# A change to a kernel

A Trainium2 kernel in raw Bass. Each change is traced through the code before it is run; then its result is given, and at the end why.

## The inputs

The reference program's inputs, by name, type and shape:

~~~text
x: float32 [6250, 128]
src: int32 [200000]
dst: int32 [200000]
edge_type_2: int32 [200000]
edge_type_64: int32 [200000]
edge_weight: float32 [200000]
L0_gnn_W_self: float32 [128, 128]
L0_gnn_b_self: float32 [128]
L0_gnn_W_msg: float32 [128, 128]
L0_gnn_b_msg: float32 [128]
L0_gnn_rel_emb: float32 [64, 128]
L1_gnn_W0: float32 [128, 128]
L1_gnn_b0: float32 [128]
L1_gnn_W1: float32 [128, 128]
L1_gnn_b1: float32 [128]
L1_gnn_attention: float32 [2, 4, 32]
L1_gnn_scale: float32 [2, 4, 32]
L1_gnn_offset: float32 [2, 4, 32]
L2_gnn_W_data: float32 [128, 128]
L2_gnn_b_data: float32 [128]
L2_gnn_W_control: float32 [128, 128]
L2_gnn_b_control: float32 [128]
L2_gnn_W_self: float32 [128, 128]
L2_gnn_b_self: float32 [128]
L3_gnn_W: float32 [128, 128]
L3_gnn_b: float32 [128]
~~~

## The kernel

This version passes the check below. Parts that the changes do not touch are left out, as marked.

~~~python
import concourse.bass as bass
from concourse import mybir
from contextlib import ExitStack
from collections import namedtuple
P = 128
ALU = mybir.AluOpType
ACT = mybir.ActivationFunctionType
AX = mybir.AxisListType
F32 = mybir.dt.float32
F32R = mybir.dt.float32r
BF16 = mybir.dt.bfloat16
I32 = mybir.dt.int32
# ... lines 13 to 25 left out
TOP, TOP_SHIFT = 4, 2
DIG, DIG_SHIFT, DIG_RECIP = 14, 16, 4682
Unit = namedtuple("Unit", "level d part npos ngrp nf w extra")
def gnn_four_layers_kernel(nc, t, out):
    N, D = t["x"].shape
    E = t["src"].shape[0]
    REL = t["L0_gnn_rel_emb"].shape[0]
    RSHIFT = 19
    RECIP = -(-(1 << RSHIFT) // (-(-N // P)))
    NT = -(-N // P)
# ... lines 36 to 41 left out
    ND1 = -(-NT // TOP)
    NX = NT + 1
    RC = NT * NX
    NOB = 56
    MOST = E
    assert D == P and N <= PAD and NT < 64 and COLS % PADS == 0 and REL == 64
    assert GROUPS == DIG * DIG == TOP * NT and -(-E // NOB) * NOB <= SLOTS
    edges_d = nc.dram_tensor("edges", (SLOTS, NF), BF16, kind="Internal").ap()
    QUARTERS = RING = 4
    LONGEST = max(NT * (r + 1) // QUARTERS - NT * r // QUARTERS for r in range(QUARTERS))
    tab_d = nc.dram_tensor("tables", (NX * QUARTERS, P, LONGEST * P), BF16, kind="Internal").ap()
    with ExitStack() as ctx:
        def sb(name, shape, dt, c=ctx):
            return c.enter_context(nc.sbuf_tensor(name, shape, dt))
        def sem(name, c=ctx):
            return c.enter_context(nc.semaphore(name))
# ... lines 58 to 63 left out
        def twice(ap, n):
            return ap.unsqueeze(2).broadcast_to([P, n, 2])
# ... lines 66 to 87 left out
        relw = sb("relw", [REL, P + 1], F32)
        B = sb("B", [P, NT, P], F32)
        terms_at = nc.sbuf_base
        SUMS_BYTES = -(-NT * XW * 4 // 32) * 32
        ROW = 2 * P + 2
        terms = sb("terms", [P, (SUMS_BYTES + NT * ROW * 4) // 2], BF16)
        X = terms[:, 0:NT * 3 * P].rearrange("p (t s d) -> p t s d", s=3, d=P)
        early = terms[:, NT * 3 * P:NT * 6 * P]
        A1 = terms[:, 0:NT * XW * 2].bitcast(F32).rearrange("p (t w) -> p t w", w=XW)
        Xr = nc.alloc_sbuf_tensor_at("Xr", [P, NT, ROW], F32R, offset=terms_at + SUMS_BYTES)
        deg_in = sb("deg_in", [P, NT], F32)
        rel_p = early[:, 0:2 * RC].rearrange("p (c b) -> p c b", b=2)
        spare = early[:, 2 * RC:]
        recs = sb("recs", [P, RC, REC // 4], F32)
        recs_h = recs[:, :, :].bitcast(BF16)
        recs_v = recs_h.rearrange("p c (k x) -> p c k x", k=2)
        edges = terms[:, 0:COLS * NF].rearrange("p (c f) -> p c f", f=NF)
        first = terms[:, COLS * NF:COLS * NF + ND1 * GROUPS * 8].rearrange("p (d f c) -> p d f c", c=GROUPS, f=8)
        with ExitStack() as c1:
            raw = recs[:, :, :].bitcast(I32).rearrange("p c w -> p (c w)")
            psrc, pdst, esrc, edst, ety2 = [raw[:, j * COLS:(j + 1) * COLS] for j in range(5)]
            ew = recs[:, :, :].rearrange("p c w -> p (c w)")[:, 5 * COLS:6 * COLS]
            iota_1 = sb("iota_1", [P, 16], BF16, c1)
            tri_b = sb("tri_b", [P, P], BF16, c1)
# ... lines 112 to 118 stand in the diff
            O = sb("O", [P, 2, 512], BF16, c1)
            R = sb("R", [P, 2, 512], BF16, c1)
            M = sb("M", [P, 512], BF16, c1)
            rank = sb("rank", [P, 2, 32], F32, c1)
            place = sb("place", [P, 2, 32, 2], BF16, c1)
            VO = sb("VO", [P, 2, 32 * 8 * DIG], BF16, c1)
            PM = sb("PM", [P, 2, 32, P], BF16, c1)
            ety64 = PM[:, :, :, :].rearrange("p h n w -> p (h n w)")[:, 0:2 * COLS].bitcast(I32)
            out_hot = sb("out_hot", [P, 2, 16, NTE + P + 2], BF16, c1)
            dego = sb("dego", [NT, P], F32, c1)
            degs = sb("degs", [P, NT], F32, c1)
            valid = sb("valid", [P, 2], F32, c1)
            total_of = sb("total_of", [P, 1], F32, c1)
            junk = out_hot[:, :, :, :].rearrange("p h n w -> p (h n w)")
            WT = sb("WT0", [P, 2, P], F32, c1)
            wnat = sb("wnat0", [P, 3, P], F32, c1)
            relT = sb("relT0", [P, REL], F32, c1)
            bias = sb("bias0", [P, 2, P], F32, c1)
            rel_r = sb("rel_r0", [REL, P], F32, c1)
            xT = sb("xT0", [P, P], F32, c1)
            msg = sb("msg0", [P, P], F32, c1)
            pR = [ps(f"pR{i}", [P, 512], c1) for i in range(2)]
            pV = [ps(f"pV{i}", [P, 512], c1) for i in range(2)]
            pD = ps("pD", [P, 512], c1)
            pL = ps("pL", [P, 3, P], c1)
# ... lines 144 to 153 stand in the diff
                if level == 2 and d == ND1 - 1:
                    w = 4
                if level == 3:
                    for j in range(min(TOP, NT - TOP * d)):
                        if j * NT // (2 * DIG) == part:
                            w, extra = 16, (TOP * d + j, j * NT // DIG % 2, j * NT % DIG)
                npos, ngrp, nf = ((8, 4, 8), (DIG, 2, 7), (DIG, 2, 6))[level - 1]
                return Unit(level, d, part, npos, ngrp, nf, w, extra)
            units = [unit_of(1, 0, n) for n in range(COLS // 32)]
            A_N = len(units)
            ready = {}
            for d in range(ND1 + 1):
                if d < ND1:
                    units += [unit_of(2, d, r) for r in range(DIG // 2)]
                    ready[d] = len(units)
                if d > 0:
                    units += [unit_of(3, d - 1, r) for r in range(DIG // 2 if d < ND1 else 2)]
            UN = len(units)
            phases = [(0, A_N), (A_N, UN)]
            done_with = {u.d: n + 1 for n, u in enumerate(units) if u.level == 3}
# ... lines 174 to 179 stand in the diff
            def fields_of(n):
                u = units[n]
                held = u.nf + (2 if u.level == 1 else 1)
                return V[:, n % 3, 0:u.npos * u.ngrp * held, :].rearrange("p (f c) b -> p f c b", f=held)
            with nc.Block() as block:
                full = E // COLS
                rest = E - full * COLS
                LOAD = 16 * (len(by_sixteens(full)) + (1 if rest else 0))
                XIN = 16 * (1 + len(by_sixteens(P - 1)))
                def load_edges(eng, tl, name, done):
                    for a, b in by_sixteens(full):
                        eng.dma_start(tl[a:b, 0:COLS], t[name][a * COLS:b * COLS].rearrange("(p c) -> p c", c=COLS)).then_inc(done, 16)
                    if rest:
                        eng.dma_start(tl[full:full + 1, 0:rest], t[name][full * COLS:E].rearrange("(p c) -> p c", p=1)).then_inc(done, 16)
                @block.sync
                def _(sp):
                    sp.wait_ge(pads, 5)
                    for tl, name, done in ((esrc, "src", ends[0]), (edst, "dst", ends[1])):
                        load_edges(sp, tl, name, done)
                    for j, w in enumerate(("L0_gnn_W_msg", "L0_gnn_W_self")):
                        sp.dma_start(wnat[:, j, :], t[w]).then_inc(s_load, 16)
                    sp.dma_start(wnat[0:REL, 2, :], t["L0_gnn_rel_emb"]).then_inc(s_load, 16)
# ... lines 202 to 213 left out
                def _(gp):
# ... lines 215 to 217 left out
                            base=PAD, channel_multiplier=0).then_inc(pads, 1)
                    gp.iota(iota_1[:, :], pattern=[[1, 16]], base=1, channel_multiplier=0,
                            allow_small_or_imprecise_dtypes=True).then_inc(consts, 1)
                    gp.iota(iota_b[:, :], pattern=[[1, 2 * P]], base=0, channel_multiplier=0,
                            allow_small_or_imprecise_dtypes=True).then_inc(consts, 1)
                    gp.memset(tri_b[:, :], 1.0).then_inc(tri_made, 1)
                    gp.wait_ge(tri_made, 1)
                    gp.affine_select(out=tri_b[:, :], in_=tri_b[:, :], compare_op=ALU.is_gt, fill=0.0,
                                     base=0, pattern=[[1, P]], channel_multiplier=-1).then_inc(consts, 1)
                    gp.memset(ones_b[:, :], 1.0).then_inc(consts, 1)
                    gp.memset(zero_b[:, :], 0.0).then_inc(consts, 1)
                    gp.memset(ident_f[:, :], 0.0).then_inc(tri_made, 1)
                    gp.wait_ge(tri_made, 2)
                    gp.affine_select(out=ident_f[:, :], in_=ident_f[:, :], compare_op=ALU.not_equal, fill=1.0,
                                     base=0, pattern=[[-1, P]], channel_multiplier=1).then_inc(consts, 1)
                    gp.wait_ge(consts, 6)
                    gp.memset(B[96:P, N - (P - 1) * NT:NT, :], 0.0).then_inc(s_pad, 1)
                    gp.wait_ge(s_pad, 1)
                    gp.memset(ones_f[:, :], 1.0).then_inc(consts, 1)
                    gp.iota(iota_f[:, :], pattern=[[1, P]], base=0, channel_multiplier=0,
                            allow_small_or_imprecise_dtypes=True).then_inc(consts, 1)
                    gp.memset(one_b[:, :], 1.0).then_inc(consts, 1)
# ... lines 240 to 256 stand in the diff
                    act.wait_ge(ends[0], LOAD)
                    act.wait_ge(ends[1], LOAD)
                    for tl, name in ((ew, "edge_weight"), (ety2, "edge_type_2"), (ety64, "edge_type_64")):
                        load_edges(act, tl, name, loads)
                    act.wait_ge(prep, 3)
                    act.activation(edges[:, :, F_SL], psrc, ACT.Copy, bias=1.0).then_inc(fields, 1)
                    act.activation(edges[:, :, F_TS], esrc, ACT.Copy).then_inc(fields, 1)
                    act.wait_ge(prep, 6)
                    act.activation(edges[:, :, F_DL], pdst, ACT.Copy, bias=1.0).then_inc(fields, 1)
                    act.activation(edges[:, :, F_TD], edst, ACT.Copy).then_inc(fields, 1)
                    act.wait_ge(prep, 11)
                    act.activation(edges[:, :, F_D1], psrc, ACT.Copy, bias=1.0).then_inc(fields, 1)
                    act.activation(edges[:, :, F_D2], pdst, ACT.Copy, bias=1.0).then_inc(fields, 1)
                    act.activation(edges[:, :, F_D3], edst, ACT.Copy, bias=1.0).then_inc(fields, 1)
                    def double(n):
                        u = units[n]
                        cols = u.npos * u.ngrp
                        if n >= 3:
                            act.wait_ge(s_val, n - 2)
                            act.wait_ge(s_outhot, 2 * min(n - 2, A_N))
                        if u.level == 1:
                            act.activation(fields_of(n), edges[:, u.part * 32:(u.part + 1) * 32, 0:10].rearrange("p c f -> p f c").unsqueeze(3).broadcast_to([P, 10, 32, 2]), ACT.Copy).then_inc(s_dup, 1)
                        elif u.level == 2:
                            act.wait_ge(s_ev, A_N)
                            held = first[:, u.d, :, :].rearrange("p f (a g) -> p (f a) g", g=DIG)[:, :, 2 * u.part:2 * u.part + 2]
                            act.activation(V[:, n % 3, 0:cols * 8, :].rearrange("p (a g) b -> p a g b", g=2), held.unsqueeze(3).broadcast_to([P, 8 * DIG, 2, 2]), ACT.Copy).then_inc(s_dup, 1)
                        else:
                            act.wait_ge(s_ev, ready[u.d])
                            held = second[:, u.d % 2, u.part, :, :, :].rearrange("p f a g -> p (f a g)")
                            act.activation(V[:, n % 3, 0:cols * 7, :], twice(held, cols * 7), ACT.Copy).then_inc(s_dup, 1)
                    def looked(n):
# ... lines 288 to 292 left out
                        act.activation(R[:, n % 2, 0:k], pR[n % 2][:, 0:k], ACT.Copy).then_inc(s_look, 1)
                    def paired(n):
# ... lines 295 to 299 left out
                        act.activation(place[:, n % 2, 0:cols, :], twice(rank[:, n % 2, 0:cols], cols), ACT.Copy).then_inc(s_pair, 1)
                    def evict(n):
                        u = units[n]
                        act.wait_ge(s_out, n + 1)
                        got = pV[n % 2][:, 0:u.ngrp * u.nf * u.w].rearrange("p (g f b) -> p g b f", f=u.nf, b=u.w)
                        if u.level == 1:
                            there = first[:, :, :, 4 * u.part:4 * u.part + 4]
                            act.activation(there, got[:, :, 0:ND1, :].rearrange("p g b f -> p b f g"), ACT.Copy).then_inc(s_ev, 1)
                        elif u.level == 2:
                            if u.d >= 2:
                                act.wait_ge(s_dup, done_with[u.d - 2])
                            for g in range(2):
                                there = second[:, u.d % 2, 0:u.w // 2, :, 2 * u.part + g, :]
                                ins = act.activation(there, got[:, g, :, :].rearrange("p (a b) f -> p a f b", b=2), ACT.Copy)
                            ins.then_inc(s_ev, 1)
                        else:
                            for g in range(2):
                                key = u.d * GROUPS + (2 * u.part + g) * DIG
                                end = min(key + DIG, BUCKETS)
                                turn = min(end, -(-key // NT) * NT) if key % NT else key
                                pieces = [(a, b, a - key) for a, b in ((key, turn), (turn, end)) if a < b]
                                pieces = [(a // NT * NX + a % NT, b - a, at) for a, b, at in pieces]
                                if u.extra is not None and u.extra[1] == g:
                                    pieces.append((u.extra[0] * NX + NT, 1, DIG))
                                for col, k, at in pieces:
                                    part = got[:, g, at:at + k, :]
# ... lines 326 to 331 stand in the diff
                        act.activation(relT[:, :], pW[:, 2 * P:2 * P + REL], ACT.Copy).then_inc(wt_made, 1)
                    act.wait_ge(prep, PREP)
                    act.wait_ge(fields, FIELDS)
                    for a, b in phases:
                        double(a)
                        double(a + 1)
                        looked(a)
                        for n in range(a, b):
                            paired(n)
                            if n > a:
                                evict(n - 1)
                            if n + 1 < b:
                                looked(n + 1)
                            i, sub = slot_of(n)
                            if sub == 1:
                                act.wait_ge(s_tp, i + 1)
                                if i >= 1:
                                    act.wait_ge(s_y, i)
                                act.activation(xT[:, :], pL[:, 0, :], ACT.Copy).then_inc(s_xt, 1)
                            if n + 2 < b:
                                double(n + 2)
                            if n == A_N - 8:
                                weights_turned()
# ... lines 355 to 361 stand in the diff
                        u = units[n]
                        row = u.ngrp * u.w
                        k = u.npos * row
                        pe.wait_ge(s_hot, n + 1)
                        if n >= 2:
                            pe.wait_ge(s_look, n - 1)
                        pe.matmul(pR[n % 2][:, 0:k], tri_b[:, :], O[:, n % 2, 0:k], start=True, stop=False, skip_group_check=True)
                        for j in range(u.npos - 1):
                            m = u.npos - 1 - j
                            mm = pe.matmul(pR[n % 2][:, (j + 1) * row:k].rearrange("p (m r) -> p m r", r=row), ones_b[:, :],
                                           O[:, n % 2, j * row:(j + 1) * row].unsqueeze(1).broadcast_to([P, m, row]), start=False, stop=m == 1, skip_group_check=True)
                        mm.then_inc(s_cnt, 1)
                    def route(n):
                        u = units[n]
                        row = u.nf * u.w
                        pe.wait_ge(s_val, n + 1)
                        pe.wait_ge(s_perm, n + 1)
                        if n >= 2:
                            pe.wait_ge(s_ev, n - 1)
                        values = VO[:, n % 2, 0:u.npos * u.ngrp * row].rearrange("p (f c b) -> p f c b", f=u.nf, b=u.w)
                        for g in range(u.ngrp):
                            for j in range(u.npos):
                                col = j * u.ngrp + g
# ... lines 385 to 387 left out
                    def sources(n):
                        for h in range(2):
                            pe.wait_ge(s_outhot, 2 * n + h + 1)
# ... lines 391 to 393 left out
                            mm.then_inc(s_outadd, 1)
                    pe.wait_ge(consts, 11)
                    for a, b in phases:
                        count(a)
                        for n in range(a, b):
                            if n + 1 < b:
                                count(n + 1)
                            if n == A_N - 10:
# ... lines 402 to 404 left out
                                pe.transpose(pW[:, 2 * P:2 * P + REL], wnat[0:REL, 2, :], ident_f[0:REL, 0:REL]).then_inc(turned, 1)
                            if n == A_N + 4:
                                pe.wait_ge(wt_made, 2)
                                pe.matmul(pW[0:REL, 0:P], relT[:, :], WT[:, 0, :], start=True, stop=True).then_inc(s_wt, 1)
                            i, sub = slot_of(n)
                            if sub == 0:
                                pe.wait_ge(s_xin, XIN)
                                pe.wait_ge(s_xt, i)
                                pe.transpose(pL[:, 0, :], B[:, i, :], ident_f[:, :]).then_inc(s_tp, 1)
                            if sub == 1:
                                pe.wait_ge(s_xt, i + 1)
                                if i >= 1:
                                    pe.wait_ge(s_lin, (i - 1) * LIN + 2)
                                for w in range(2):
                                    mm = pe.matmul(pL[:, 1 + w, :], xT[:, :], WT[:, w, :], start=True, stop=True)
                                mm.then_inc(s_y, 1)
                            if n == A_N + 20 + 8:
                                pe.wait_ge(s_deg, 1)
                                pe.transpose(pW[:, P:P + NT], dego[:, :], ident_f[0:NT, 0:NT]).then_inc(s_deg, 1)
# ... lines 424 to 426 left out
                    pe.wait_ge(s_valid, 2)
                    for k in range(2):
                        mm = pe.matmul(pD[:, 0:1], ones_f[:, :], valid[:, k:k + 1], start=k == 0, stop=k == 1)
                    mm.then_inc(s_total, 1)
                @block.vector
                def _(v):
# ... lines 433 to 440 left out
                    def place_and_tile(p, e):
                        link(v.tensor_scalar(p, e, float(RECIP), None, ALU.mult))
                        link(v.tensor_scalar(p, p, RSHIFT, None, ALU.logical_shift_right))
                        link(v.scalar_tensor_tensor(out=e, in0=p, scalar=-float(NT), in1=e, op0=ALU.mult, op1=ALU.add))
# ... lines 445 to 450 left out
                    link(v.scalar_tensor_tensor(out=esrc, in0=psrc, scalar=-float(TOP), in1=esrc, op0=ALU.mult, op1=ALU.add))
                    link(v.scalar_tensor_tensor(out=edst, in0=esrc, scalar=float(NT), in1=edst, op0=ALU.mult, op1=ALU.add))
                    link(v.tensor_scalar(pdst, edst, float(DIG_RECIP), None, ALU.mult))
                    v.tensor_scalar(pdst, pdst, DIG_SHIFT, None, ALU.logical_shift_right).then_inc(s_link, 1)
                    v.wait_ge(s_link, 1)
                    link(v.scalar_tensor_tensor(out=edst, in0=pdst, scalar=-float(DIG), in1=edst, op0=ALU.mult, op1=ALU.add))
# ... lines 457 to 461 left out
                    v.tensor_scalar(ety2, ety2, 0.0, float(REL), ALU.not_equal, ALU.mult).then_inc(s_link, 1)
                    v.tensor_scalar(ety64, ety64, 0.0, float(REL - 1), ALU.max, ALU.min).then_inc(s_link, 1)
                    v.wait_ge(s_link, 3)
# ... lines 465 to 467 left out
                    v.memset(relx[:, :, :], 0.0).then_inc(s_link, 1)
# ... lines 469 to 478 left out
                    def ranks(n):
# ... lines 480 to 494 left out
                        v.scalar_tensor_tensor(out=o[:, :, DIG], in0=r, scalar=float(P), in1=o[:, :, b], op0=ALU.is_ge, op1=ALU.mult).then_inc(s_more, 1)
                        v.wait_ge(s_more, mores[0])
                        v.scalar_tensor_tensor(out=r, in0=o[:, :, DIG], scalar=-float(P), in1=r, op0=ALU.mult, op1=ALU.add).then_inc(s_rank, 1)
                        v.tensor_tensor(o[:, :, b], o[:, :, b], o[:, :, DIG], ALU.subtract).then_inc(s_more, 1)
                        mores[0] += 1
                    def linear(n, step):
                        i, sub = slot_of(n)
                        after_last = sub == 0 and i >= 1 or (n == LIN_AT + 3 * NT)
                        if step == 0 and after_last:
                            i = (n - LIN_AT) // 3 - 1
                            v.wait_ge(s_lin, i * LIN + 6)
                            v.tensor_tensor(X[:, i, 2, :], msg[:, :], X[:, i, 1, :], ALU.subtract).then_inc(s_lin, 1)
# ... lines 507 to 510 left out
                        if step == 0:
                            v.wait_ge(s_y, i + 1)
                            if i >= 1:
                                v.wait_ge(s_lin, i * LIN)
                            v.tensor_tensor(msg[:, :], pL[:, 1, :], bias[:, 0, :], ALU.add).then_inc(s_lin, 1)
                            v.tensor_tensor(own_x, own_x, pL[:, 2, :], ALU.add).then_inc(s_lin, 1)
                        if step == 1:
                            if i == 0:
                                v.wait_ge(s_stored, 16)
                            v.wait_ge(s_lin, i * LIN + 2)
                            v.tensor_scalar(X[:, i, 0, :], msg[:, :], 1.0, None, ALU.mult).then_inc(s_lin, 1)
                        if step == 2:
                            v.wait_ge(s_lin, i * LIN + 3)
                            v.tensor_tensor(msg[:, :], msg[:, :], X[:, i, 0, :], ALU.subtract).then_inc(s_lin, 1)
                            v.tensor_tensor(own_x, own_x, bias[:, 1, :], ALU.add).then_inc(s_lin, 1)
                        if step == 3:
                            v.wait_ge(s_lin, i * LIN + 5)
                            v.tensor_scalar(X[:, i, 1, :], msg[:, :], 1.0, None, ALU.mult).then_inc(s_lin, 1)
                    def degrees(n):
                        if n == A_N + 20 + 4:
                            v.wait_ge(s_outadd, 2 * A_N)
                            v.tensor_copy(dego[:, :], pD[0:NT, 0:P]).then_inc(s_deg, 1)
                        if n == A_N + 20 + 11:
                            v.wait_ge(s_deg, 2)
                            v.tensor_scalar(degs[:, :], pW[:, P:P + NT], 1.0, None, ALU.add).then_inc(s_deg, 2)
                        if n == A_N + 20 + 18:
                            v.wait_ge(s_deg, 5)
                            v.reciprocal(deg_out[:, :], degs[:, :]).then_inc(s_deg, 1)
                    def relations(n):
                        steps = (lambda: v.tensor_copy(relw[:, 0:P], pW[0:REL, 0:P]),
                                 lambda: v.tensor_copy(relx[0:REL, 0, :], pW[0:REL, 0:P]),
                                 lambda: v.tensor_tensor(rel_r[:, :], pW[0:REL, 0:P], relx[0:REL, 0, :], ALU.subtract),
                                 lambda: v.tensor_copy(relx[0:REL, 1, :], rel_r[:, :]),
                                 lambda: v.tensor_tensor(relx[0:REL, 2, :], rel_r[:, :], relx[0:REL, 1, :], ALU.subtract))
                        k = n - (A_N + 8)
                        if 0 <= k < len(steps):
                            if k == 0:
                                v.wait_ge(s_wt, 1)
                            v.wait_ge(s_link, 4 + k)
                            steps[k]().then_inc(s_link, 1)
                    def counted(k, a, b):
                        v.scalar_tensor_tensor(out=junk[:, 0:b - a], in0=recs_v[:, a:b, 1, 0], scalar=0.0, in1=one_b[:, 0:1].broadcast_to([P, b - a]),
                                               op0=ALU.is_ge, op1=ALU.mult, accum_out=valid[:, k:k + 1]).then_inc(s_valid, 1)
                    def sources(n):
                        for h in range(2):
                            if n >= 1:
                                v.wait_ge(s_outadd, 2 * n + h - 1)
                            for at, w, field in ((0, NTE, F_TS), (NTE, P + 2, F_SL)):
# ... lines 559 to 564 stand in the diff
                        for n in range(a, b):
                            u = units[n]
                            cols = u.npos * u.ngrp
                            v.wait_ge(s_look, n + 1)
                            if n >= 1:
                                v.wait_ge(s_rank, n)
                            v.tensor_tensor(M[:, 0:cols * u.w], O[:, n % 2, 0:cols * u.w], R[:, n % 2, 0:cols * u.w], ALU.mult).then_inc(s_mul, 1)
                            linear(n, 0)
# ... lines 573 to 579 stand in the diff
                            if u.extra is not None:
                                v.wait_ge(s_more, mores[0])
                            pairs = fields_of(n)[:, 0:u.nf, :, :]
                            where = O[:, n % 2, 0:cols * u.w].rearrange("p (n a b) -> p n a b", b=2, a=u.w // 2)
                            v.tensor_tensor(VO[:, n % 2, 0:cols * u.nf * u.w].rearrange("p (f n a b) -> p f n a b", b=2, a=u.w // 2, f=u.nf),
                                            where.unsqueeze(1).broadcast_to([P, u.nf, cols, u.w // 2, 2]),
                                            pairs.unsqueeze(3).broadcast_to([P, u.nf, cols, u.w // 2, 2]), ALU.mult).then_inc(s_val, 1)
                            linear(n, 3)
                            degrees(n)
                            relations(n)
                            v.wait_ge(s_pair, n + 1)
                            equal(v, PM[:, n % 2, 0:cols, :], place[:, n % 2, 0:cols, :], cols, P).then_inc(s_perm, 1)
                            if n < A_N:
                                sources(n)
                            if n == done_with[ND1 - 3] + 3:
# ... lines 595 to 600 stand in the diff
                    v.tensor_scalar(total_of[:, :], pD[:, 0:1], float(SLOTS) - 0.5, None, ALU.is_lt).then_inc(s_total, 1)
                    v.wait_ge(s_total, 2)
                    v.tensor_scalar(shut[:, :], total_of[:, :], -4096.0, None, ALU.mult).then_inc(s_total, 1)
                    v.tensor_scalar(n_over[:, :], total_of[0:1, :], float(E), None, ALU.mult)
                    v.wait_ge(s_total, 3)
                    v.tensor_scalar(iota_own[:, :], iota_b[:, :], shut[:, 0:1], None, ALU.subtract)
        A = sb("A", [P, NT, XW], F32)
        sl_f = sb("sl_f", [P, RC], F32)
        DEPTH = 2
        NI = -(-E // NOB)
        NJ = NOB // (2 * PAIR)
        carved = [0]
        def carve(words):
            carved[0] += words
            return sl_f[:, carved[0] - words:carved[0]]
        over = carve(NOB * REC // 4)
        over_h = over.bitcast(BF16).rearrange("p (c h) -> p c h", h=REC // 2)
        over_v = over_h.rearrange("p c (k x) -> p c k x", k=2)
        over_in = carve(NOB * NF // 2)[0:1, :].bitcast(BF16).rearrange("p (c f) -> p c f", f=NF)
        over_sl = carve(NOB)
        over_rel = over_sl.bitcast(BF16).rearrange("p (c b) -> p c b", b=2)
        over_t = carve(NOB)
        tiles = sb("tiles", [1, NOB, 2], U8)
        G7 = max(d for d in range(1, 9) if NT % d == 0)
        NB = NT // G7
# ... lines 626 to 650 left out
        def aggregate_shared(mode, name, acc):
# ... lines 652 to 656 left out
            with ExitStack() as c:
# ... lines 658 to 672 left out
                with nc.Block() as block:
                    if mode == "relation":
                        @block.gpsimd
                        def _(gp):
                            gp.memset(acc[:, 0:NT // 2, :], 0.0).then_inc(s_clear, 1)
                    @block.vector
                    def _(v):
# ... lines 680 to 684 left out
                        def codes(o):
# ... lines 686 to 692 left out
                            kind = over_v[:, :, 1, 3]
# ... lines 694 to 699 left out
                            if mode == "relation":
                                link(v.tensor_scalar(over_t[:, :], kind, float(REL), -float(REL), ALU.is_ge, ALU.mult))
                                link(v.tensor_tensor(over_rel[:, :, :], twice(kind, NOB), twice(over_t[:, :], NOB), ALU.add))
                            else:
                                link(v.tensor_scalar(over_t[:, :], kind, float(REL), None, ALU.is_ge))
                                link(v.tensor_copy(kind, over_t[:, :]))
# ... lines 706 to 709 left out
                            if mode == "typed":
                                link(v.scalar_tensor_tensor(out=over_rel[:, :, :], in0=twice(kind, NOB), scalar=float(P), in1=osl,
# ... lines 712 to 771 left out
                    def _(act):
                        act.sem_inc(s_cs, DEPTH)
                        def evacuate(g, par):
                            act.wait_ge(s_c, g + 3)
                            act.wait_ge(s_o, g + 1)
                            act.activation(Cs[:, par, :, :], pC[par][:, :, :], ACT.Copy).then_inc(s_cs, 1)
# ... lines 778 to 795 left out
                    def _(pe):
# ... lines 797 to 857 left out
        def aggregate_own(mode, name, acc, k):
# ... lines 859 to 862 left out
            chunks = NT if by_source else NX
            TN = NX if by_source else NT
# ... lines 865 to 870 left out
            with ExitStack() as c:
                if mode == "weighted":
# ... lines 873 to 876 left out
                    wt = sl_f[:, 2 * room:2 * room + 6 * NX].bitcast(BF16).rearrange("p (h n s b) -> p h n s b", h=2, s=3, b=2)
# ... lines 878 to 900 left out
                rel_n = sb(f"rel_n{name}", [REL, P], F32, c) if mode == "relation" else None
# ... lines 902 to 939 left out
                s_total = sem(f"t_total{name}", c) if mode != "weighted" else None
# ... lines 941 to 952 left out
                s_bare, s_wt = [sem(f"{n}{name}", c) if k == 2 else None for n in ("t_bare", "t_wt")]
# ... lines 954 to 980 left out
                with nc.Block() as block:
                    @block.sync
                    def _(sp):
# ... lines 984 to 1020 left out
                    if k in (1, 2):
                        @block.gpsimd
                        def _(gp):
                            if mode == "weighted":
                                for i in range(NT):
                                    chunk = slice(i * NX, (i + 1) * NX)
                                    if i >= 2:
                                        gp.wait_ge(s_hot, (i - 1) * NQ)
                                    gp.tensor_copy(wt[:, i % 2, :, 0:2, :], recs_h[:, chunk, H_W:H_W + 2].unsqueeze(3).broadcast_to([P, NX, 2, 2]))
                                    gp.tensor_copy(wt[:, i % 2, :, 2, :], twice(recs_h[:, chunk, H_W2], NX)).then_inc(s_wt, 1)
# ... lines 1031 to 1037 left out
                    def _(v):
# ... lines 1039 to 1041 left out
                        def bare_of(Q):
# ... lines 1043 to 1046 left out
                            equal_both_own(v, bare[Q % 3][:, 0:n, :, :], places_of(i * NX + cut[q], n), n, P).then_inc(s_bare, 1)
                        def make(i, q):
# ... lines 1049 to 1057 left out
                            own = bass.DynSlice(cut[q] * NX + (b - 1 if b else NT), n, NX) if by_source else None
                            if mode == "weighted":
# ... lines 1060 to 1063 left out
                                v.wait_ge(s_wt, b + 1)
# ... lines 1065 to 1068 left out
                            elif mode == "plain":
                                ins = equal_both_own(v, places_hot[:, par, 0:n, :, :], places_of(b * NX + cut[q], n), n, P)
                            else:
                                equal(v, h2[:, par, 0:n, :], recs_h[:, own, H_DL:H_DL + 2], n, P, own=True)
                                if mode == "relation":
                                    equal(v, h3[:, par, 0:n, :], rel_p[:, own, :], n, 64, own=True)
# ... lines 1075 to 1078 left out
                        def halve(i):
                            summed(i)
                            if mode == "typed":
                                number = A1[:, tile_of(i), P:P + 1]
                                v.tensor_tensor(number, number, pO[i % SUMS][:, 2 * P:2 * P + 1], ALU.add)
                                v.tensor_reduce(total[:, 1, :], pO[i % SUMS][:, 0:2 * P].rearrange("p (s d) -> p d s", s=2), AX.X, ALU.add).then_inc(s_total, 1)
                            else:
                                if mode == "relation":
                                    v.wait_ge(s_taken, i + 1)
                                v.tensor_reduce(total[:, 0, :], pO[i % SUMS][:, 0:parts * P].rearrange("p (s d) -> p d s", s=parts), AX.X, ALU.add).then_inc(s_total, 1)
# ... lines 1089 to 1096 left out
                        def take(i):
# ... lines 1098 to 1101 left out
                            else:
                                if mode == "relation":
                                    v.wait_ge(s_relm, i + 1)
                                    v.wait_ge(s_total, 2 * i + 1)
                                    degree = acc[:, bass.ds(tile_of(i), 1), P]
                                    v.tensor_tensor(degree, degree, pE[:, P:P + 1], ALU.add)
                                    v.tensor_tensor(total[:, 0, :], total[:, 0, :], pE[:, 0:P], ALU.add).then_inc(s_total, 1)
                                    v.wait_ge(s_total, 2 * i + 2)
                                else:
                                    halve(i)
                                    v.wait_ge(s_total, i + 1)
# ... lines 1113 to 1143 left out
                        def recode():
                            sl = recs_h[:, :, H_SL:H_SL + 2]
                            if k in (2, 3):
                                v.wait_ge(s_hot, TN * NQ)
                                v.scalar_tensor_tensor(out=sl, in0=twice(recs_h[:, :, H_KIND], RC), scalar=float(P) if k == 2 else -float(P), in1=sl,
# ... lines 1149 to 1389 left out
                    def _(act):
                        act.sem_inc(s_cs, PRE)
                        if mode == "weighted":
                            act.activation(Xr[:, :, 2 * P:ROW], one_b[:, :].unsqueeze(1).broadcast_to([P, NT, ROW - 2 * P]), ACT.Copy)
                        def weights():
                            if nW:
                                act.wait_ge(s_written, 1)
                                act.activation(WT[:, :, :], pN[:, 0:nW, :], ACT.Copy).then_inc(s_read, 1)
                        def node(m, tl, q):
# ... lines 1399 to 1404 left out
                            def normal(dst, hf):
                                act.wait_ge(s_scaled, m + 1)
                                lo, hi = HALVES[hf]
                                for j in range(lo, hi):
                                    one = B[:, m * G7 + j, :]
                                    ins = act.activation(one if dst is None else dst[:, j, :], one, ACT.Identity, scale=sd[:, j:j + 1], bias=nb[:, j:j + 1])
                                if hf == 1:
                                    ins.then_inc(s_new, 1)
                            def turned(use, hf):
                                lo, hi = HALVES[hf]
                                act.wait_ge(s_written, pn(m, use + 1))
                                act.activation(xT[:, 0:hi - lo, :], pN[:, 0:hi - lo, :], ACT.Copy).then_inc(s_read, 1)
                            def keep():
                                act.wait_ge(s_new, m + 1)
                                act.activation(B[:, m * G7:(m + 1) * G7, :], W1[:, :, :], ACT.Copy)
# ... lines 1420 to 1439 left out
                            if k == 2:
# ... lines 1441 to 1451 left out
                                if (tl, q) == (3, 3):
                                    act.wait_ge(s_step, m * STEPS[k] + STEPS[k] - 1)
                                    act.activation(Xr[:, m * G7:(m + 1) * G7, 0:P], sqr, ACT.Copy)
                            if k == 3:
                                for u, (hf, source, slot) in enumerate(SPLIT):
# ... lines 1457 to 1459 left out
                                    if source == 0 and tl * NQ + q == slot + 3:
                                        act.wait_ge(s_written, pn(m, 2 * u + 2))
                                        act.activation(acc[:, m * G7 + lo:m * G7 + hi, 0:P], pN[:, 0:hi - lo, :], ACT.Copy).then_inc(s_read, 1)
# ... lines 1463 to 1469 left out
                                for use, at, hf in ((13, (5, 3), 0), (15, (6, 0), 1)):
                                    lo, hi = HALVES[hf]
                                    if (tl, q) == at:
                                        act.wait_ge(s_written, pn(m, use + 1))
                                        for j in range(lo, hi):
                                            ins = act.activation(acc[:, m * G7 + j, 0:P], pN[:, j - lo, :], ACT.Copy, scale=dg[:, j:j + 1])
# ... lines 1476 to 1481 left out
                        def batch(o, m):
                            for tl, i in turns(o):
                                for u in range(U):
                                    n = cut[u + 1] - cut[u]
                                    if mode == "typed":
# ... lines 1487 to 1489 left out
                                        act.activation(kept_r[:, u % 2, 0:n, :], kept[G % RING][:, 0:n, :], ACT.Copy).then_inc(s_kept, 1)
                                    act.wait_ge(s_c, i * U + u + 1 + PRE)
                                    act.wait_ge(s_o, i * U + u - 1 + PRE)
                                    if mode == "relation":
# ... lines 1494 to 1496 left out
                                        act.activation(stored(i, u, 0, n), pC[u % 2][:, 0:n, :], ACT.Copy).then_inc(s_cs, 1)
                                    else:
                                        act.activation(Cs[:, u % 2, 0:n, :], pC[u % 2][:, 0:n, :], ACT.Copy).then_inc(s_cs, 1)
# ... lines 1500 to 1505 left out
                        def relations_turned(i):
                            act.wait_ge(s_relt, i + 1)
                            act.activation(rel_n[:, :], pE[0:REL, 2 * P:3 * P], ACT.Copy).then_inc(s_reln, 1)
# ... lines 1509 to 1515 left out
                        for tl in range(G7):
                            for q in range(NQ):
                                node(NB - 1, tl, q)
                                for b, when in enumerate(((3, 0), (3, 1), (3, 4), (3, 7), (4, 2), (4, 5))):
                                    if k == 3 and (tl, q) == when:
                                        act.wait_ge(s_r, b + 1)
                                        act.activation(Xr[:, b * G7:(b + 1) * G7, 0:P], rests[b % RESTS], ACT.Copy).then_inc(s_x0, 1)
                    @block.tensor
                    def _(pe):
# ... lines 1525 to 1597 left out
                        def batch(o, m):
                            for tl, i in turns(o):
                                for u in range(U):
# ... lines 1601 to 1607 left out
                                    if u == 0:
                                        if i >= SUMS:
                                            if mode == "weighted":
                                                pe.wait_ge(s_taken, i - SUMS + 2)
                                            elif mode == "relation":
                                                pe.wait_ge(s_total, 2 * (i - SUMS) + 1)
                                                pe.wait_ge(s_rel, i - SUMS + 1)
                                            else:
                                                pe.wait_ge(s_total, i - SUMS + 1)
# ... lines 1617 to 1650 left out
                        def turn_relations(i):
# ... lines 1652 to 1654 left out
                            pe.transpose(pE[0:REL, 2 * P:3 * P], rel_t[:, 0:REL], ident_f[:, :]).then_inc(s_relt, 1)
                        def relations(i):
                            pe.wait_ge(s_reln, i + 1)
                            if i >= 1:
                                pe.wait_ge(s_total, 2 * i)
# ... lines 1660 to 1670 left out
        def softmax_weights():
            with ExitStack() as c:
# ... lines 1673 to 1678 left out
                with nc.Block() as block:
                    @block.vector
                    def _(v):
# ... lines 1682 to 1688 left out
                    def _(gp):
# ... lines 1690 to 1692 left out
                    def _(act):
                        act.wait_ge(s_e, 1)
                        act.activation(q, q, ACT.Exp).then_inc(s_ex, 1)
        def split_last_states():
            with ExitStack() as c:
                high = sb("high", [P, G7, P], F32, c)
                T = slice((NB - 1) * G7, NB * G7)
                with nc.Block() as block:
                    @block.vector
                    def _(v):
                        v.tensor_scalar(high[:, :, :].bitcast(I32), A[:, T, 0:P].bitcast(I32), -(1 << 12), None, ALU.bitwise_and).then_inc(s_r, 1)
                        v.wait_ge(s_r, NB)
                        v.tensor_tensor(Xr[:, T, P:2 * P], A[:, T, 0:P], high[:, :, :], ALU.subtract).then_inc(s_x1, 1)
                    @block.scalar
                    def _(act):
                        act.wait_ge(s_r, NB)
                        act.activation(Xr[:, T, 0:P], high[:, :, :], ACT.Copy).then_inc(s_x0, 1)
# ... lines 1710 to 1724 left out
def kernel(**inputs):
# ... lines 1726 to 1731 left out
    for name in _INS:
        a = _np.ascontiguousarray(inputs[name])
        arrays[f"in_{name}"] = a
        args[name] = nc.dram_tensor(f"in_{name}", a.shape, _mybir.dt.from_np(a.dtype), kind="ExternalInput").ap()
    out = nc.dram_tensor("out_0", inputs["x"].shape, _mybir.dt.float32, kind="ExternalOutput").ap()
# ... lines 1737 to 1739 left out
~~~

## The check

Each version is built for the chip and then run in the instruction-level simulator with its race detector on. The run must end, and the outputs must be finite and agree with the reference within bounds. A version can fail by a data race, a semaphore race, a deadlock, NaN or inf, wrong values, a read of memory that it has not written, or a refusal by the build. The simulator fills memory that was never written with NaN and refuses most reads of bytes that still belong to an earlier tile. The race detector takes semaphore waits and drains, with what follows from them, as order. Queue order serves between TensorE's matmuls and transposes, except in the row-tile case below; on another engine it does not order a compute instruction's write after an earlier compute instruction's read, whatever the distance. It also counts as data races, when nothing orders them, two engines on one PSUM bank and 32-partition quadrant, reads included; two matmuls from different row tiles of one tiling mode into one bank and quadrant; and two Pool instructions in which different Q7 cores both read or both write the same 16 partitions, the cores being counted from each operand's start partition. A wait on an engine's compute instruction covers its earlier compute instructions. Most reads of SBUF or PSUM bytes last written under another tensor's name are refused, padding included.

## Change 1, to the kernel above

~~~diff
--- before.py
+++ after.py
@@ -112,7 +112,7 @@
             ones_b = sb("ones_b", [P, P], BF16, c1)
             ones_f = sb("ones_f", [P, P], F32, c1)
             zero_b = sb("zero_b", [P, P], BF16, c1)
-            beyond = sb("beyond", [P, TOP * NX], BF16, c1)
+            beyond = sb("beyond", [P, 2, TOP * NX], BF16, c1)
             shut = sb("shut", [P, 1], F32, c1)
             second = sb("second", [P, 2, DIG // 2, 7, DIG, 2], BF16, c1)
             V = sb("V", [P, 3, 32 * 10, 2], BF16, c1)
@@ -144,10 +144,10 @@
             pW = ps("pW", [P, 512], c1)
             names = ("loads", "pads", "consts", "tri_made", "prep", "fields", "s_pad0", "s_load0", "s_xin0", "s_stored", "turned", "wt_made",
                      "s_dup", "s_hot", "s_cnt", "s_look", "s_mul", "s_rank", "s_more", "s_pair", "s_val", "s_perm", "s_out", "s_ev",
-                     "s_outhot", "s_outadd", "s_deg", "s_tp0", "s_xt0", "s_y0", "s_lin0", "s_link0", "s_wt0", "s_valid", "s_total", "s_kind")
+                     "s_outhot", "s_outadd", "s_deg", "s_tp0", "s_xt0", "s_y0", "s_lin0", "s_link0", "s_wt0", "s_valid", "s_total", "s_kind", "s_type")
             (loads, pads, consts, tri_made, prep, fields, s_pad, s_load, s_xin, s_stored, turned, wt_made,
              s_dup, s_hot, s_cnt, s_look, s_mul, s_rank, s_more, s_pair, s_val, s_perm, s_out, s_ev,
-             s_outhot, s_outadd, s_deg, s_tp, s_xt, s_y, s_lin, s_link, s_wt, s_valid, s_total, s_kind) = [sem(n, c1) for n in names]
+             s_outhot, s_outadd, s_deg, s_tp, s_xt, s_y, s_lin, s_link, s_wt, s_valid, s_total, s_kind, s_type) = [sem(n, c1) for n in names]
             ends = [sem(f"ends{i}", c1) for i in range(2)]
             def unit_of(level, d, part):
                 w, extra = DIG, None
@@ -174,6 +174,9 @@
             LIN, LIN_AT = 7, A_N + 28
             assert LIN_AT + 3 * NT + 1 <= UN
             PREP, FIELDS = 16, 7
+            def kinds_of(d):
+                a, b = d * TOP * NX, min((d + 1) * TOP, NT) * NX
+                return recs_v[:, a:b, 1, 3], beyond[:, d % 2, 0:b - a], rel_p[:, a:b, :], b - a
             def slot_of(n):
                 i, sub = divmod(n - LIN_AT, 3)
                 return (i, sub) if 0 <= i < NT else (None, None)
@@ -240,17 +243,6 @@
                     gp.memset(eps[:, 0:1], 1e-5).then_inc(consts, 1)
                     gp.memset(eps[:, 1:2], 1e-9).then_inc(consts, 1)
                     gp.wait_ge(consts, 11)
-                    for d in range(ND1):
-                        a, b = d * TOP * NX, min((d + 1) * TOP, NT) * NX
-                        kind, high = recs_v[:, a:b, 1, 3], beyond[:, 0:b - a]
-                        gp.wait_ge(s_ev, done_with[d])
-                        gp.wait_ge(s_kind, 3 * d)
-                        gp.tensor_scalar(high, kind, float(REL), -float(REL), ALU.is_ge, ALU.mult).then_inc(s_kind, 1)
-                        gp.wait_ge(s_kind, 3 * d + 1)
-                        gp.tensor_tensor(rel_p[:, a:b, :], twice(kind, b - a), twice(high, b - a), ALU.add).then_inc(s_kind, 1)
-                        gp.wait_ge(s_kind, 3 * d + 2)
-                        gp.tensor_scalar(kind, high, -1.0 / REL, None, ALU.mult).then_inc(s_kind, 1)
-                    gp.wait_ge(s_kind, 3 * ND1)
                 @block.scalar
                 def _(act):
                     act.wait_ge(pads, 5)
@@ -326,6 +318,10 @@
                                     act.activation(recs_v[:, col:col + k, :, 0:2], part[:, :, 0:2].unsqueeze(3).broadcast_to([P, k, 2, 2]), ACT.Copy, bias=-1.0)
                                     ins = act.activation(recs_v[:, col:col + k, :, 2:4].rearrange("p c k x -> p c x k"), part[:, :, 2:6].rearrange("p c (x k) -> p c x k", k=2), ACT.Copy)
                             ins.then_inc(s_ev, 1)
+                    def types(d):
+                        kind, high, _, _ = kinds_of(d)
+                        act.wait_ge(s_kind, 2 * d + 2)
+                        act.activation(kind, high, ACT.Copy, scale=-1.0 / REL).then_inc(s_type, 1)
                     def weights_turned():
                         act.wait_ge(turned, 3)
                         act.activation(WT[:, :, :].rearrange("p w n -> p (w n)"), pW[:, 0:2 * P], ACT.Copy).then_inc(wt_made, 1)
@@ -355,7 +351,14 @@
                             if n == A_N + 20 + 14:
                                 act.wait_ge(s_deg, 4)
                                 act.activation(degs[:, :], degs[:, :], ACT.Sqrt).then_inc(s_deg, 1)
+                            for d in range(ND1):
+                                if n == done_with[d] + 6:
+                                    types(d)
                         evict(b - 1)
+                    for d in range(ND1):
+                        if done_with[d] + 6 >= UN:
+                            types(d)
+                    act.wait_ge(s_type, ND1)
                 @block.tensor
                 def _(pe):
                     def count(n):
@@ -559,6 +562,17 @@
                                 codes = fields_of(n)[:, field, h * 16:(h + 1) * 16, :]
                                 ins = equal(v, out_hot[:, h, :, at:at + w], codes, 16, w)
                             ins.then_inc(s_outhot, 1)
+                    def beyond_of(d):
+                        kind, high, _, _ = kinds_of(d)
+                        v.wait_ge(s_ev, done_with[d])
+                        if d >= 2:
+                            v.wait_ge(s_type, d - 1)
+                            v.wait_ge(s_kind, 2 * d - 2)
+                        v.tensor_scalar(high, kind, float(REL), -float(REL), ALU.is_ge, ALU.mult).then_inc(s_kind, 1)
+                    def relation_of(d):
+                        kind, high, rel, n = kinds_of(d)
+                        v.wait_ge(s_kind, 2 * d + 1)
+                        v.tensor_tensor(rel, twice(kind, n), twice(high, n), ALU.add).then_inc(s_kind, 1)
                     mores = [0]
                     for a, b in phases:
                         hot(a)
@@ -573,7 +587,13 @@
                             if n + 1 < b:
                                 hot(n + 1)
                             linear(n, 1)
+                            for d in range(ND1):
+                                if n == done_with[d] + 3:
+                                    beyond_of(d)
                             ranks(n)
+                            for d in range(ND1):
+                                if n == done_with[d] + 3:
+                                    relation_of(d)
                             linear(n, 2)
                             if n >= 2:
                                 v.wait_ge(s_out, n - 1)
@@ -595,6 +615,10 @@
                                 v.wait_ge(s_ev, done_with[ND1 - 3])
                                 counted(0, 0, (ND1 - 2) * TOP * NX)
                     v.wait_ge(s_ev, UN)
+                    late = [d for d in range(ND1) if done_with[d] + 3 >= UN]
+                    for d in late:
+                        beyond_of(d)
+                        relation_of(d)
                     v.wait_ge(s_valid, 1)
                     counted(1, (ND1 - 2) * TOP * NX, RC)
                     v.wait_ge(s_total, 1)
~~~

### Trace

1. The diff, hunk by hunk.
 - `beyond` becomes `[P, 2, TOP * NX]` BF16, two slots.
 - A semaphore `s_type` is added to both the name string and the unpacking tuple, in the last place of each.
 - `kinds_of(d)` returns views: `recs_v[:, a:b, 1, 3]`, `beyond[:, d % 2, ...]`, `rel_p[:, a:b, :]`, and a count.
 - Pool's loop over d goes, with its `s_kind` and `s_ev` waits.
 - Scalar gains `types(d)`, which writes `kind` from `high` and increments `s_type`.
 - Scalar calls it at `done_with[d] + 6`, then for the late d, then waits for `s_type` at ND1.
 - Vector gains `beyond_of` and `relation_of`, each incrementing `s_kind`.
 - Vector calls them around `ranks(n)` at `done_with[d] + 3`.
 - Vector calls them again for `late` after `v.wait_ge(s_ev, UN)`.

2. Numbers. `assert GROUPS == DIG * DIG == TOP * NT` gives GROUPS = 196, NT = 49, ND1 = 13, NX = 50, RC = 2450. Level 1 writes `first[..., 4 * u.part:4 * u.part + 4]` across 196 groups, which fits A_N = 49 and COLS = 1568. Units: 49, then 7 for d = 0, then 14 for each of d = 1..12, then 2, so UN = 226. `done_with[0]` = 70, `done_with[d]` = 70 + 14d up to `done_with[11]` = 224, and `done_with[12]` = 226.

3. Is every d handled exactly once on both engines? Vector: the triggers are 73, 87, ..., 213 for d = 0..10. For d = 11 and 12 they are 227 and 229, at or above 226, so `late` is [11, 12]. Scalar: 76, ..., 216 for d = 0..10, then 230 and 232 go to the trailing loop. Both sides run d in ascending order, once each. Vector increments `s_kind` 26 times and Scalar increments `s_type` 13 times, which meets `act.wait_ge(s_type, ND1)`.

4. Do the thresholds name the right increments? `beyond_of(d)` brings `s_kind` to 2d + 1 and `relation_of(d)` brings it to 2d + 2. `relation_of` waits for 2d + 1, and `types` waits for 2d + 2. For d = 0 these are 1 and 2; for d = 6, 13 and 14; for d = 12, 25 and 26. `beyond_of(2)` waits for `s_type` 1 and `s_kind` 2, which are `types(0)` and `relation_of(0)`. All `s_kind` increments come from Vector, whose queue the Trainium skill's PSUM page calls strict FIFO, and `beyond_of(d+1)` follows `relation_of(d)` there. Only Scalar increments `s_type`. No wait has two possible sources.

5. Can Vector's wait at n = 73 for `s_ev` 70 lock up? `s_ev` 70 is `evict(69)`, which Scalar issues in iteration 70 after `paired(70)`. It waits for `s_out` 70, PE's `route(69)`, which waits for `s_val` 70 and `s_perm` 70, both from Vector iteration 69. Scalar's own steps to that point, `looked(70)` and `double(71)`, depend on Vector work no later than iteration 70. Vector 73 is later than all of it, so the wait is fed. A middle trip, d = 6 at n = 157, waits for 154 in the same way.

6. Can Scalar's `types(d)` lock up? At the end of Scalar iteration 76 it waits for `s_kind` 2, issued by Vector in iteration 73. What Vector 73 needs from Scalar is `looked(73)`, the doubles up to about 74, `paired(73)` and, by step 5, `evict(69)`; all were issued before the end of Scalar iteration 76. At the end, Scalar runs `evict(225)` before the late `types`. Vector's `s_ev` 226 is thus met without them. `beyond_of(11)` needs `s_type` 10, which is `types(9)` at n = 202; `beyond_of(12)` needs `s_type` 11, which is `types(10)` at n = 216. No cycle remains.

7. Hazards on `high`. Slot d % 2 is written by `beyond_of(d)`, read by `relation_of(d)` on Vector and `types(d)` on Scalar, and rewritten at d + 2. Vector queue order does not protect a write after a read in the detector, but `v.wait_ge(s_kind, 2 * d - 2)` covers the Vector read and `v.wait_ge(s_type, d - 1)` covers the Scalar read. The VectorE page warns that same-engine read-after-write needs a semaphore; `v.wait_ge(s_kind, 2 * d + 1)` supplies it. The first trips, d = 0 and 1, use fresh slots.

8. Hazards on `kind`. `evict` writes it on Scalar, with keys d * 196 onward mapping to columns 200d to 200d + 199, the range of `kinds_of(d)`; the extra column (TOP*d + j)*NX + NT lies inside too. Vector reads it after `s_ev` at `done_with[d]`. `types(d)` overwrites it only after `s_kind` 2d + 2, which covers both Vector reads and, through Vector's `s_ev` wait, Scalar's own earlier write. `counted` reads `recs_v[:, a:b, 1, 0]`, other bytes than x = 3. For d = 12 only tile 48 exists and n = 50.

9. Does `rel_p` land on live bytes of `terms`? It starts at NT*3*P = 18816 elements, which is where X ends, and runs 4900 elements. `first` starts at 1568*NF; NF is in a left-out line. If NF is 12, `first` starts at 18816 as well, and part d of `rel_p` (400d to 400d + 399) falls in `first[0]` to `first[3]`. For d = 0 that is `first[0]`, last read by `double(55)`. The part for d = 4 reaches `first[1]`, last read in the sixties. Scalar issued those reads before `evict(done_with[d] - 1)`, and a wait on that eviction covers them. `v.wait_ge(s_ev, done_with[d])` thus gives Vector order after them. The exact NF cannot be seen; the removed Pool code wrote the same slices behind the same threshold on `s_ev`, so the order with Scalar is the same in either case. Other users of that range may also sit in lines left out.

10. Values. `high` is -64 or 0; `rel` is `kind` or `kind` - 64; `types` computes -1/64 * `high`, giving 1 or 0. These equal the old results, and each is exact in BF16. The scale is an immediate, which ACTIVATE allows, and Copy with a scale appears elsewhere in the kernel.

11. Operand rules and names. All operands are in SBUF and start at partition 0, so the two-input quadrant hazard of the VectorE page does not arise. `twice` adds the third axis to 2-D views of equal length n. `beyond` grows by 400 bytes per partition, a small amount; the total cannot be formed.

12. Waits that went with the Pool block: `gp.wait_ge(s_kind, 3 * ND1)` held the block open until the work was done. `act.wait_ge(s_type, ND1)` now holds it, and `types(12)` implies all of Vector's `s_kind` work. A left-out line still waiting for `s_kind` above 26 would hang; none is printed.

13. Weighing. No fault was found in the printed lines. The riskiest new access is the reuse of `beyond[:, d % 2]`, closed by `v.wait_ge(s_type, d - 1)` with `v.wait_ge(s_kind, 2 * d - 2)`. The next is `types` overwriting `kind`, closed by `act.wait_ge(s_kind, 2 * d + 2)`. What is left is the unseen layout of `terms` and unseen users of `s_kind`. The forecast is a pass.

Verdict before the run: it passes the check (chance of passing: 89 in 100).

### Result

The version passed the check. It also gave the right result on a Trainium2 chip.

## Why change 1 passed

A near version failed with a data race:

~~~text
RaceCondition: Single-core race (core 0)
WRITE(recs) without proper synchronization with prior op READ(recs) which is DVE instruction #1875, but this WRITE is only synchronized with DVE instructions through #1873.
Prior Instruction I-20363 : DVE TensorTensor wait:S[s_kind]>=23 out=[dt.bfloat16@terms_set+23216:[[38228, 128], [1, 400]]] in=[dt.bfloat16@recs_set+17607:[[19600, 128], [8, 200], [0, 2]], dt.bfloat16@beyond_set+200:[[400, 128], [1, 200], [0, 2]]] op=AluOpType.add  update:S[s_kind]++1
[cut]
~~~

From that version to this one:

~~~diff
--- before.py
+++ after.py
@@ -619,8 +619,7 @@
                     for d in late:
                         beyond_of(d)
+                        relation_of(d)
                     v.wait_ge(s_valid, 1)
                     counted(1, (ND1 - 2) * TOP * NX, RC)
-                    for d in late:
-                        relation_of(d)
                     v.wait_ge(s_total, 1)
                     v.tensor_scalar(total_of[:, :], pD[:, 0:1], float(SLOTS) - 0.5, None, ALU.is_lt).then_inc(s_total, 1)
~~~

The place where it could most easily have broken is the in-place overwrite of `kind`. `types` waits with `act.wait_ge(s_kind, 2 * d + 2)`. That is a bare count, so it stands for `relation_of(d)` only while Vector alternates `beyond_of(d)` and `relation_of(d)`. This version alternates inside the unit loop, and in the late loop, where `relation_of(d)` directly follows `beyond_of(d)`.

The near version ran both late `beyond_of` calls first. `beyond_of(11)` brings `s_kind` to 23 and `beyond_of(12)` to 24. 24 is exactly what `types(11)` needs, yet `relation_of(11)` comes only after `counted`.

The message names that read. The wait is for 23 = 2·11 + 1, recs offset 17607 = 11·1600 + 7, and beyond offset 200 is slot 1. The read is #1875, while the write is ordered only through #1873. That gap fits `beyond_of(12)`, `counted`, `relation_of(11)` as three consecutive instructions. The cut message does not print the writer; it is likely Scalar's `types(11)`, the only printed write of `kind` after its eviction.

The deciding rule, that a wait covers the compute instruction whose increment meets it and that engine's compute instructions before it, comes from the check; the counts come from the code.

The trace in hindsight. The forecast was right. Step 4 decided it, with "`beyond_of(d+1)` follows `relation_of(d)` there"; step 8 then used the 2d + 2 threshold against the overwrite of `kind`. The unit counts, triggers and thresholds recount as stated. Step 9 rested on a left-out line for NF, guessed as 12; the message's output offset 23216 = 18816 + 11·400 confirms where `rel_p` starts, but not NF. The pass settles, for the simulator, the doubt about other users of that range and step 12's doubt about an unseen wait on `s_kind`.

To carry over. When work moves to engines that share one counting semaphore across two kinds of step, list the increments in the producer's actual order, tail loops included, and check that each threshold is reached by the step it is meant to stand for.
